# A change to a kernel

A Trainium2 kernel in Tile. Each change is traced through the code before it is run; then its result is given, and at the end why.

## The inputs

The reference program's inputs, by name, type and shape:

~~~text
x: float32 [6250, 128]
src: int32 [100000]
dst: int32 [100000]
edge_attr_16: float32 [100000, 16]
L0_gnn_Wk: float32 [128, 128]
L0_gnn_bk: float32 [128]
L0_gnn_Wq: float32 [128, 128]
L0_gnn_bq: float32 [128]
L0_gnn_Wv: float32 [128, 128]
L0_gnn_bv: float32 [128]
L0_gnn_Wa: float32 [128, 128]
L0_gnn_ba: float32 [128]
L0_gnn_rel_att: float32 [8, 16, 16]
L0_gnn_rel_msg: float32 [8, 16, 16]
L0_gnn_rel_pri: float32 [8]
L0_gnn_skip: float32 [1]
L1_gnn_We: float32 [16, 128]
L1_gnn_be: float32 [128]
L1_gnn_W1: float32 [4, 128, 128]
L1_gnn_b1: float32 [4, 128]
L1_gnn_W2: float32 [4, 128, 128]
L1_gnn_b2: float32 [4, 128]
L1_gnn_gamma: float32 [4, 128]
L1_gnn_beta: float32 [4, 128]
L2_gnn_W1: float32 [128, 128]
L2_gnn_b1: float32 [128]
L2_gnn_W2: float32 [128, 128]
L2_gnn_b2: float32 [128]
L3_gnn_W: float32 [128, 128]
L3_gnn_W_self: float32 [128, 128]
~~~

## The kernel

This version passes the check below. Parts that the changes do not touch are left out, as marked.

~~~python
from contextlib import ExitStack
import concourse.bass as bass
import concourse.tile as tile
from concourse import mybir
from concourse.masks import make_identity
from concourse._compat import with_exitstack
F32 = mybir.dt.float32
I32 = mybir.dt.int32
AF = mybir.ActivationFunctionType
ALU = mybir.AluOpType
AX = mybir.AxisListType
PSUM = bass.MemoryType.PSUM
DRAM = bass.MemoryType.DRAM
P = 128
N = 6250
E = 100000
D = 128
NB = 49
NFULL = N // P
NTAIL = N - NFULL * P
H = 8
DK = D // H
EC = 16
LAYERS = 4
LN_EPS = 1e-5
BIG = 1e30
G = 2
GS = G * P
GSHIFT = GS.bit_length() - 1
Q = 4
NT = -(-((E + NB * (GS - 1)) // GS * G) // 8) * 8
NG = NT // G
NO = NT // 8
PE_, EPP = 125, E // 125
# ... lines 35 to 41 stand in the diff
    ident = const.tile([P, P], F32)
    make_identity(nc, ident)
    col = const.tile([P, P], F32)
    nc.gpsimd.iota(col, pattern=[[1, P]], base=0, channel_multiplier=0,
                   allow_small_or_imprecise_dtypes=True)
    ones = const.tile([P, 1], F32)
    nc.vector.memset(ones, 1.0)
    def row_bcast(v, name, n):
        t = const.tile([P, n], F32, name=name)
        nc.sync.dma_start(t, bass.AP(tensor=v.tensor, offset=v.offset, ap=[[0, P], [1, n]]))
        return t
    x_sb = const.tile([P, NB, D], F32)
    h_sb = const.tile([P, NB, D], F32)
    src_sb = const.tile([P, NT], I32)
    lo_sb = const.tile([P, NT], F32)
    gblk = const.tile([1, NG], I32)
    deg = const.tile([P, NB], F32)
    stats = const.tile([P, NB, 2], F32)
    rstd = const.tile([P, NB, 1], F32)
    nc.vector.memset(x_sb[:, NFULL, :], 0.0)
    nc.sync.dma_start(x_sb[:, :NFULL, :],
                      a["x"][:NFULL * P, :].rearrange("(b p) f -> p b f", p=P))
    nc.sync.dma_start(x_sb[:NTAIL, NFULL, :], a["x"][NFULL * P:, :])
    rec_d = dram.tile([NT * P, RW], I32, name="rec_d")
    rec_view = rec_d.rearrange("(p t) w -> p t w", t=NT)
    def table(name):
        return dram.tile([NB * P, D], F32, name=name)
    def table_rows(t, c0, c1):
        return t[c0 * P:c1 * P, :].rearrange("(b p) f -> p b f", p=P)
    CHUNKS = [(c, min(c + 4, NB)) for c in range(0, NB, 4)]
    def sort_edges():
        with tc.tile_pool(name="sort", bufs=1) as sp, tc.tile_pool(name="sortw", bufs=3) as sw, \
                tc.tile_pool(name="sortp", bufs=1, space=PSUM) as pp:
            CH = 110
            pad = sp.tile([P, CH, RW], I32)
            nc.vector.memset(pad, 0)
            nc.vector.memset(pad[:, :, 1:2].bitcast(F32), -1.0)
            for c in range(0, NT, CH):
                nc.sync.dma_start(rec_view[:, c:c + CH, :], pad[:, :min(CH, NT - c), :])
            dst_i = sp.tile([PE_, EPP], I32)
            nc.sync.dma_start(dst_i, a["dst"].rearrange("(p j) -> p j", j=EPP))
            src_i = sp.tile([PE_, EPP], I32)
            nc.sync.dma_start(src_i, a["src"].rearrange("(p j) -> p j", j=EPP))
            rec = sp.tile([PE_, EPP, RW], I32)
            ea = a["edge_attr_16"].rearrange("(p j) w -> p j w", j=EPP)
            EH = EPP // 8
            for c in range(0, EPP, EH):
                part = sw.tile([PE_, EH, EC], F32, name="ea_part", bufs=2)
                nc.sync.dma_start(part, ea[:, c:c + EH, :])
                nc.scalar.copy(rec[:, c:c + EH, 2:].bitcast(F32), part)
            tmp_i = sp.tile([PE_, EPP], I32)
# ... lines 93 to 95 left out
            hi_i = sp.tile([PE_, EPP], I32)
            nc.vector.tensor_scalar(hi_i, dst_i, 7, None, op0=ALU.logical_shift_right)
            hi = sp.tile([PE_, EPP], F32)
            nc.vector.tensor_copy(hi, hi_i)
            cnt = sp.tile([PE_, NB], F32)
            for b in range(NB):
                m = sw.tile([PE_, EPP], F32, name="m")
                nc.vector.tensor_scalar(m, hi, float(b), None, op0=ALU.is_equal)
                nc.vector.tensor_reduce(cnt[:, b:b + 1], m, AX.X, ALU.add)
            rowi = sp.tile([P, 1], F32)
            nc.gpsimd.iota(rowi, pattern=[[0, 1]], base=0, channel_multiplier=1,
                           allow_small_or_imprecise_dtypes=True)
            before = sp.tile([P, P], F32)
            nc.vector.tensor_scalar(before, col, rowi, None, op0=ALU.is_gt)
            upto = sp.tile([P, P], F32)
            nc.vector.tensor_scalar(upto, col, rowi, None, op0=ALU.is_ge)
# ... lines 112 to 122 left out
            end = sp.tile([NB, 1], F32)
            nc.vector.tensor_copy(end, end_p)
            gi = sp.tile([NB, NG], F32)
            nc.gpsimd.iota(gi, pattern=[[1, NG]], base=0, channel_multiplier=0,
                           allow_small_or_imprecise_dtypes=True)
# ... lines 128 to 162 left out
        with tc.tile_pool(name="slots", bufs=2) as sp:
# ... lines 164 to 170 left out
    def inverse_roots(eps):
        nc.vector.tensor_scalar(rstd, stats[:, :, 1:2], eps, None, op0=ALU.add)
        nc.scalar.activation(rstd, rstd, AF.Sqrt)
        nc.vector.reciprocal(rstd, rstd)
    def block_stats(pool, src, b):
        st = pool.tile([P, 6], F32, name="bnst")
        nc.vector.bn_stats(st, src)
        nc.vector.bn_aggr(stats[:, b, :], st)
    def normalized(dst, src, b):
        nc.vector.tensor_scalar(dst, src, stats[:, b, 0:1], rstd[:, b, :],
                                op0=ALU.subtract, op1=ALU.mult)
    def ln_relu(pool, tab=None):
        for b in range(NB):
            block_stats(pool, x_sb[:, b, :], b)
        inverse_roots(LN_EPS)
        for c0, c1 in CHUNKS:
            for b in range(c0, c1):
                normalized(h_sb[:, b, :], x_sb[:, b, :], b)
            nc.scalar.activation(h_sb[:, c0:c1, :], h_sb[:, c0:c1, :], AF.Relu)
            if tab is not None:
                nc.sync.dma_start(table_rows(tab, c0, c1), h_sb[:, c0:c1, :])
    def transposed(pool, psum, src, c0, c1):
        pt = psum.tile([P, 4, P], F32, name="pt")
        for b in range(c0, c1):
            nc.tensor.transpose(pt[:, b - c0, :], src[:, b, :D], ident)
        t = pool.tile([P, 4, P], F32, name="hT")
        nc.scalar.copy(t[:, :c1 - c0, :], pt[:, :c1 - c0, :])
        return t
    def onehot(pool, t0):
        oh = pool.tile([P, Q, P], F32, name="oh")
        nc.vector.tensor_tensor(oh, col[:, None, :].to_broadcast([P, Q, P]),
                                lo_sb[:, t0:t0 + Q, None].to_broadcast([P, Q, P]), ALU.is_equal)
        return oh
    def gather(pool, tab, t0):
        xg = pool.tile([P, Q, D], F32, name="xg")
        for j in range(Q):
            nc.gpsimd.indirect_dma_start(
                out=xg[:, j, :], out_offset=None, in_=tab,
                in_offset=bass.IndirectOffsetOnAxis(ap=src_sb[:, t0 + j:t0 + j + 1], axis=0))
        return xg
    users = {}
    def block_of(engine, g):
        load = lambda: engine.value_load(gblk[0:1, g:g + 1], min_val=0, max_val=NB - 1)
        before = users.setdefault(engine.engine, [])
# ... lines 215 to 221 left out
        ps = psum.tile([P, Q // G, w], F32, name="agg")
# ... lines 223 to 232 left out
    def layer0():
        pre = "L0_gnn_"
        k_tab, v_tab = table("k_tab"), table("v_tab")
        with tc.tile_pool(name="l0", bufs=1) as lp:
# ... lines 237 to 243 left out
            with tc.tile_pool(name="l0q", bufs=1) as qp:
                q_sb = qp.tile([P, NB, D], F32)
                sc = qp.tile([P, NT, H], F32)
                with tc.tile_pool(name="l0w", bufs=1) as wp, \
                        tc.tile_pool(name="l0d", bufs=3) as dp, \
# ... lines 249 to 271 left out
                        pt = pp.tile([P, 4, P], F32, name="pt")
# ... lines 273 to 275 left out
                        pw = pp.tile([P, 3, D], F32, name="pq")
# ... lines 277 to 295 left out
                            pq = pp.tile([P, 3, D], F32, name="pq")
# ... lines 297 to 303 left out
                with tc.tile_pool(name="pa", bufs=3) as ep, \
                        tc.tile_pool(name="pam", bufs=2) as mp, \
# ... lines 306 to 309 left out
                        po = pp.tile([P, Q, P], F32, name="po")
                        for j in range(Q):
                            nc.tensor.transpose(po[:, j, :], oh[:, j, :], ident)
                        ohT = ep.tile([P, Q, P], F32, name="ohT")
# ... lines 314 to 316 left out
                        pq = pp.tile([P, Q, D], F32, name="pq")
# ... lines 318 to 324 left out
                        prod = ep.tile([P, Q, D], F32, name="prod")
# ... lines 326 to 353 left out
                        po = pp.tile([P, Q, P], F32, name="po")
                        for j in range(Q):
                            nc.tensor.transpose(po[:, j, :], oh[:, j, :], ident)
                        ohT = ep.tile([P, Q, P], F32, name="ohT")
# ... lines 358 to 368 left out
                        wv = ep.tile([P, Q, CW], F32, name="wv")
# ... lines 370 to 378 left out
            with tc.tile_pool(name="l0e", bufs=3) as dp, \
# ... lines 380 to 389 left out
                    po = pp.tile([P, 4, D], F32, name="po")
# ... lines 391 to 402 left out
    accp = ctx.enter_context(tc.tile_pool(name="accp", bufs=1))
    acc = accp.tile([P, NB, D], F32)
    def layer1():
        pre = "L1_gnn_"
        with tc.tile_pool(name="l1", bufs=1) as lp:
# ... lines 408 to 423 left out
            with tc.tile_pool(name="l1r", bufs=2) as rp, \
# ... lines 425 to 432 left out
                    pt = pp.tile([P, 4, P], F32, name="pt")
# ... lines 434 to 438 left out
            for l in range(LAYERS):
# ... lines 440 to 451 left out
                        ev = ep.tile([P, Q, D], F32, name="ev")
# ... lines 453 to 461 left out
                with tc.tile_pool(name="l1n", bufs=3) as dp, \
                        tc.tile_pool(name="l1np", bufs=2, space=PSUM) as pp:
                    for c0, c1 in CHUNKS:
                        n = c1 - c0
                        hT = transposed(dp, pp, acc, c0, c1)
                        p1 = pp.tile([P, 4, P], F32, name="p1")
# ... lines 468 to 470 left out
                        nc.scalar.activation(s[:, :n, :], p1[:, :n, :], AF.Silu,
                                             bias=b1[:, l:l + 1])
                        p2 = pp.tile([P, 4, D], F32, name="p2")
# ... lines 474 to 483 left out
                    for c0, c1 in CHUNKS:
# ... lines 485 to 487 left out
                        hc = h_sb[:, c0:c1, :]
# ... lines 489 to 497 left out
    layer1()
    def plain_pass(tab, name):
        with tc.tile_pool(name=name, bufs=3) as ep, \
                tc.tile_pool(name=name + "p", bufs=2, space=PSUM) as pp:
            for t0 in range(0, NT, Q):
                xg = gather(ep, tab, t0)
                oh = onehot(ep, t0)
                segment_add(pp, acc, t0, oh, xg, D)
    def layer2():
        pre = "L2_gnn_"
        with tc.tile_pool(name="l2", bufs=1) as lp:
            dinv = lp.tile([P, NB, 1], F32)
            nc.vector.tensor_scalar(dinv[:, :, 0], deg, 1.0, None, op0=ALU.add)
            nc.scalar.activation(dinv, dinv, AF.Sqrt)
            nc.vector.reciprocal(dinv, dinv)
            for l in (1, 2):
                w = lp.tile([P, D], F32, name=f"w{l}")
                nc.sync.dma_start(w, a[pre + f"W{l}"])
                bias = row_bcast(a[pre + f"b{l}"], f"l2b{l}", D)
                tab = table(f"l2_tab{l}")
                with tc.tile_pool(name=f"l2d{l}", bufs=3) as dp, \
                        tc.tile_pool(name=f"l2dp{l}", bufs=2, space=PSUM) as pp:
                    if l == 1:
                        ln_relu(dp)
                    for c0, c1 in CHUNKS:
                        hT = transposed(dp, pp, h_sb, c0, c1)
                        ph = pp.tile([P, 4, D], F32, name="ph")
                        for b in range(c0, c1):
                            nc.tensor.matmul(ph[:, b - c0, :], hT[:, b - c0, :], w,
                                             start=True, stop=True)
                        n = c1 - c0
                        nc.vector.tensor_tensor(acc[:, c0:c1, :], ph[:, :n, :],
                                                dinv[:, c0:c1, :].to_broadcast([P, n, D]),
                                                ALU.mult)
                        nc.sync.dma_start(table_rows(tab, c0, c1), acc[:, c0:c1, :])
                plain_pass(tab, f"l2e{l}")
                for c0, c1 in CHUNKS:
                    n = c1 - c0
                    hc = h_sb[:, c0:c1, :]
                    nc.vector.tensor_tensor(hc, acc[:, c0:c1, :],
                                            dinv[:, c0:c1, :].to_broadcast([P, n, D]), ALU.mult)
                    nc.vector.tensor_tensor(hc, hc, bias[:, None, :].to_broadcast([P, n, D]),
                                            ALU.add)
                    nc.scalar.activation(hc, hc, AF.Relu)
                    if l == 2:
                        nc.vector.tensor_tensor(x_sb[:, c0:c1, :], x_sb[:, c0:c1, :], hc, ALU.add)
    layer2()
    def layer3():
        pre = "L3_gnn_"
        with tc.tile_pool(name="l3", bufs=1) as lp:
            w = lp.tile([P, 2, D], F32)
            nc.sync.dma_start(w[:, 0, :], a[pre + "W"])
            nc.sync.dma_start(w[:, 1, :], a[pre + "W_self"])
            tab = table("l3_tab")
            with tc.tile_pool(name="l3d", bufs=3) as dp, \
                    tc.tile_pool(name="l3dp", bufs=2, space=PSUM) as pp:
                ln_relu(dp)
                for c0, c1 in CHUNKS:
                    n = c1 - c0
                    hT = transposed(dp, pp, h_sb, c0, c1)
                    ts = dp.tile([P, 4, D], F32, name="ts")
                    for b in range(c0, c1):
                        ph = pp.tile([P, 2, D], F32, name="ph")
                        nc.tensor.matmul(ph, hT[:, b - c0, :], w, start=True, stop=True)
                        nc.scalar.copy(ts[:, b - c0, :], ph[:, 0, :])
                        nc.vector.tensor_tensor(acc[:, b, :], ph[:, 1, :], x_sb[:, b, :], ALU.add)
                    nc.sync.dma_start(table_rows(tab, c0, c1), ts[:, :n, :])
            plain_pass(tab, "l3e")
            nc.sync.dma_start(out[:NFULL * P, :].rearrange("(b p) f -> p b f", p=P),
# ... lines 567 to 572 stand in the diff
                               "rel_msg", "rel_pri", "skip")]
    + ["L1_gnn_" + n for n in ("We", "be", "W1", "b1", "W2", "b2", "gamma", "beta")]
    + ["L2_gnn_" + n for n in ("W1", "b1", "W2", "b2")]
    + ["L3_gnn_" + n for n in ("W", "W_self")]
)
def kernel(**inputs):
    import numpy as _np
    import concourse.bacc as _bacc
    from concourse.bass_utils import run_bass_kernel_spmd as _run
    nc = _bacc.Bacc("TRN2", target_bir_lowering=False, num_devices=1)
    arrays, args = {}, {}
    for name in _INS:
        v = _np.ascontiguousarray(inputs[name])
        arrays[f"in_{name}"] = v
        args[name] = nc.dram_tensor(f"in_{name}", v.shape, mybir.dt.from_np(v.dtype),
                                    kind="ExternalInput").ap()
    out = nc.dram_tensor("out", (N, D), F32, kind="ExternalOutput").ap()
    with tile.TileContext(nc) as tc:
        gnn_stack(tc, args, out)
    r = _run(nc, [arrays], core_ids=[0])
    return r.results[0]["out"]
~~~

## The check

Each version is built for the chip and then run in the instruction-level simulator with its race detector on. The run must end, and the outputs must be finite and agree with the reference within bounds. A version can fail by a data race, a semaphore race, a deadlock, NaN or inf, wrong values, a read of memory that it has not written, or a refusal by the build. The simulator fills memory that was never written with NaN and refuses most reads of bytes that still belong to an earlier tile. Tile gives a tile its slot at its first write; tiles of one tag take their slots in the order in which the code first writes them, while other ready work may be reordered; a deadlock over slots is found when the kernel is built. The race detector takes semaphore waits and drains, with what follows from them, as order. Queue order serves between TensorE's matmuls and transposes, except in the row-tile case below; on another engine it does not order a compute instruction's write after an earlier compute instruction's read, whatever the distance. It also counts as data races, when nothing orders them, two engines on one PSUM bank and 32-partition quadrant, reads included; two matmuls from different row tiles of one tiling mode into one bank and quadrant; and two Pool instructions in which different Q7 cores both read or both write the same 16 partitions, the cores being counted from each operand's start partition. A wait on an engine's compute instruction covers its earlier compute instructions. Most reads of SBUF or PSUM bytes last written under another tensor's name are refused, padding included.

## Change 1, to the kernel above

~~~diff
--- before.py
+++ after.py
@@ -35,7 +35,7 @@
 RW = 2 + EC
 CW = D + H + 1
 @with_exitstack
-def gnn_stack(ctx: ExitStack, tc: tile.TileContext, a: dict, out: bass.AP):
+def general(ctx: ExitStack, tc: tile.TileContext, a: dict, out: bass.AP):
     nc = tc.nc
     const = ctx.enter_context(tc.tile_pool(name="const", bufs=1))
     dram = ctx.enter_context(tc.tile_pool(name="dram", bufs=1, space=DRAM))
@@ -567,6 +567,623 @@
                               acc[:, :NFULL, :])
             nc.sync.dma_start(out[NFULL * P:, :], acc[:NTAIL, NFULL, :])
     layer3()
+T = 784
+G4 = 4
+NG4 = T // G4
+GE = G4 * P
+EP = T * P
+NN = NB * P
+WMAX = NN - P
+PB = 16
+PN = PB * P
+PARTS = 4
+PT = T // PARTS
+CT = 14
+CW2 = CT * P
+CPP = PT // CT
+OFF = CW2 + 1
+K2 = 12
+DPAD = OFF + EP + CW2 + 2
+def node_rows(ap, b0, b1):
+    if b1 <= PB:
+        return ap[:PN, :].rearrange("(l b) f -> l b f", b=PB)[:, b0:b1, :]
+    return ap[b0 * P:b1 * P, :].rearrange("(b l) f -> l b f", l=P)
+def flag_irregular(tc, a, pool):
+    nc = tc.nc
+    dst = a["dst"]
+    R, C = 125, E // 125
+    d = pool.tile([R, C + 1], I32, name="fl_d")
+    nc.vector.memset(d[:, C:], N)
+    nc.sync.dma_start(d[:, :C], dst.rearrange("(p j) -> p j", j=C))
+    nc.scalar.dma_start(d[:R - 1, C:], dst[C:].rearrange("(p j) -> p j", j=C)[:, 0:1])
+    g = pool.tile([1, NG4, 2], I32, name="fl_g")
+    full = E // GE
+    for i, e in enumerate((0, GE - 1)):
+        nc.sync.dma_start(g[:, :full, i],
+                          dst[:full * GE].rearrange("(o g e) -> o g e", o=1, e=GE)[:, :, e])
+    nc.vector.tensor_copy(g[:, full, 0:1], g[:, full - 1, 1:2])
+    nc.scalar.dma_start(g[:, full, 0:1], dst[full * GE:full * GE + 1].rearrange("(o e) -> o e", o=1))
+    nc.scalar.dma_start(g[:, full, 1:2], dst[E - 1:E].rearrange("(o e) -> o e", o=1))
+    nch = T // CT
+    c = pool.tile([1, nch, 2], I32, name="fl_c")
+    for i, e in enumerate((0, CW2 - 1)):
+        nc.scalar.dma_start(c[:, :nch - 1, i],
+                            dst[:(nch - 1) * CW2].rearrange("(o g e) -> o g e", o=1, e=CW2)[:, :, e])
+    nc.sync.dma_start(c[:, nch - 1, 0:1], dst[(nch - 1) * CW2:(nch - 1) * CW2 + 1].rearrange("(o e) -> o e", o=1))
+    nc.sync.dma_start(c[:, nch - 1, 1:2], dst[E - 1:E].rearrange("(o e) -> o e", o=1))
+    bad = pool.tile([R, C], F32, name="fl_bad")
+    nc.vector.tensor_tensor(bad, d[:, :C], d[:, 1:], ALU.is_gt)
+    cnt = pool.tile([P, 3], F32, name="fl_cnt")
+    nc.vector.memset(cnt, 0.0)
+    nc.vector.tensor_reduce(cnt[:R, 0:1], bad, AX.X, ALU.max)
+    gs = pool.tile([1, NG4], F32, name="fl_gs")
+    nc.vector.tensor_tensor(gs, g[:, :, 1], g[:, :, 0], ALU.subtract)
+    nc.vector.tensor_scalar(gs, gs, float(P - 1), None, op0=ALU.is_gt)
+    nc.vector.tensor_reduce(cnt[0:1, 1:2], gs, AX.X, ALU.max)
+    cs = pool.tile([1, nch], F32, name="fl_cs")
+    nc.vector.tensor_tensor(cs, c[:, :, 1], c[:, :, 0], ALU.is_equal)
+    nc.vector.tensor_reduce(cnt[0:1, 2:3], cs, AX.X, ALU.max)
+    one = pool.tile([P, 1], F32, name="fl_one")
+    nc.vector.memset(one, 1.0)
+    tot = pool.tile([1, 1], F32, name="fl_tot")
+    flag = pool.tile([1, 1], I32, name="fl")
+    with tc.tile_pool(name="flp", bufs=1, space=PSUM) as pp:
+        ps = pp.tile([1, 3], F32, name="fl_ps")
+        nc.tensor.matmul(ps, one, cnt, start=True, stop=True)
+        nc.vector.tensor_reduce(tot, ps, AX.X, ALU.add)
+        nc.vector.tensor_scalar(flag, tot, 0.0, None, op0=ALU.is_gt)
+    return flag
+@with_exitstack
+def fast(ctx: ExitStack, tc: tile.TileContext, a: dict, out: bass.AP):
+    nc = tc.nc
+    BF16 = mybir.dt.bfloat16
+    const = ctx.enter_context(tc.tile_pool(name="f_const", bufs=1))
+    dram = ctx.enter_context(tc.tile_pool(name="f_dram", bufs=1, space=DRAM))
+    psum = ctx.enter_context(tc.tile_pool(name="f_ps", bufs=2, space=PSUM))
+    wk = ctx.enter_context(tc.tile_pool(name="f_wk", bufs=3))
+    def bank(tag, shape, bufs=2):
+        return psum.tile(shape, F32, name=tag, bufs=bufs)
+    ident = const.tile([P, P], F32, name="ident")
+    make_identity(nc, ident)
+    col = const.tile([P, P], F32, name="col")
+    nc.gpsimd.iota(col, pattern=[[1, P]], base=0, channel_multiplier=0,
+                   allow_small_or_imprecise_dtypes=True)
+    rowi = const.tile([P, 1], F32, name="rowi")
+    nc.gpsimd.iota(rowi, pattern=[[0, 1]], base=0, channel_multiplier=1,
+                   allow_small_or_imprecise_dtypes=True)
+    shift = {}
+    for s in (H, -H):
+        shift[s] = const.tile([P, P], F32, name=f"shift{'u' if s > 0 else 'd'}")
+        nc.vector.tensor_scalar(shift[s], col, rowi, float(s), op0=ALU.subtract, op1=ALU.is_equal)
+    def row_bcast(v, name, n, pool=const):
+        t = pool.tile([P, n], F32, name=name)
+        nc.sync.dma_start(t, bass.AP(tensor=v.tensor, offset=v.offset, ap=[[0, P], [1, n]]))
+        return t
+    x_sb = const.tile([P, NB, D], F32, name="x_sb")
+    acc = const.tile([P, NN], F32, name="acc")
+    stats = const.tile([P, NB, 2], F32, name="stats")
+    rstd = const.tile([P, NB, 1], F32, name="rstd")
+    src_row = const.tile([P, T], I32, name="src_row")
+    rel = const.tile([P, T], F32, name="rel")
+    w_i = const.tile([1, NG4], I32, name="w_i")
+    cnts = const.tile([P, NG4], F32, name="cnts")
+    CHUNKS = [(c, min(c + 4, NB)) for c in range(0, NB, 4)]
+    def cols(t, b0, b1):
+        if b1 <= PB:
+            return t[:, :PN].rearrange("f (l b) -> f b l", b=PB)[:, b0:b1, :]
+        return t[:, b0 * P:b1 * P].rearrange("f (b l) -> f b l", l=P)
+    srcp = dram.tile([EP], I32, name="srcp")
+    dstp = dram.tile([DPAD], I32, name="dstp")
+    def load_x():
+        nc.vector.memset(x_sb[:, NFULL, :], 0.0)
+        nc.sync.dma_start(x_sb[:, :PB, :], node_rows(a["x"], 0, PB))
+        nc.scalar.dma_start(x_sb[:, PB:NFULL, :], node_rows(a["x"], PB, NFULL))
+        nc.sync.dma_start(x_sb[:NTAIL, NFULL, :], a["x"][NFULL * P:, :])
+    def load_edges():
+        row = lambda ap: ap.rearrange("(o e) -> o e", o=1)
+        nc.sync.dma_start(srcp[:E].rearrange("(p j) -> p j", j=800),
+                          a["src"].rearrange("(p j) -> p j", j=800))
+        nc.scalar.dma_start(dstp[OFF:OFF + E].rearrange("(p j) -> p j", j=800),
+                            a["dst"].rearrange("(p j) -> p j", j=800))
+        with tc.tile_pool(name="f_ld", bufs=1) as lp:
+            neg = lp.tile([1, OFF], I32, name="negpad")
+            nc.vector.memset(neg, -1)
+            nc.scalar.dma_start(row(dstp[:OFF]), neg)
+            z = lp.tile([1, EP - E], I32, name="zpad")
+            nc.vector.memset(z, 0)
+            nc.sync.dma_start(row(srcp[E:]), z)
+            big = lp.tile([1, DPAD - OFF - E], I32, name="bigpad")
+            nc.vector.memset(big, N)
+            nc.scalar.dma_start(row(dstp[OFF + E:]), big)
+            TR = 112
+            tmp = lp.tile([P, T], F32, name="srcf")
+            dstf = lp.tile([P, T], F32, name="dstf")
+            for ap, o in ((srcp[:], tmp), (dstp[OFF:OFF + EP], dstf)):
+                raw = lp.tile([TR, T // TR, P], I32, name="raw", bufs=2)
+                nc.sync.dma_start(raw, ap.rearrange("(k q e) -> q k e", q=TR, e=P))
+                rf = lp.tile([TR, T // TR, P], F32, name="rf", bufs=2)
+                nc.vector.tensor_copy(rf, raw)
+                for k in range(0, T // TR, 4):
+                    n = min(4, T // TR - k)
+                    pt = bank("pt", [P, 4, P])
+                    for i in range(n):
+                        nc.tensor.transpose(pt[:, i, :TR], rf[:, k + i, :], ident[:TR, :TR])
+                    nc.scalar.copy(o[:, k * TR:(k + n) * TR].rearrange("p (k q) -> p k q", q=TR),
+                                   pt[:, :n, :TR])
+            nc.vector.tensor_copy(src_row, tmp)
+            w_b = lp.tile([P, NG4], I32, name="w_b")
+            nc.sync.dma_start(w_b, bass.AP(tensor=dstp.tensor, offset=dstp.offset + OFF,
+                                           ap=[[0, P], [GE, NG4]]))
+            nc.vector.tensor_scalar(w_b, w_b, float(WMAX), None, op0=ALU.min)
+            nc.vector.tensor_copy(w_i, w_b[0:1, :])
+            nc.vector.tensor_tensor(rel.rearrange("p (g t) -> p g t", t=G4),
+                                    dstf.rearrange("p (g t) -> p g t", t=G4),
+                                    w_b[:, :, None].to_broadcast([P, NG4, G4]), ALU.subtract)
+            wl = const.tile([P, NG4], F32, name="wl")
+            nc.vector.tensor_scalar(wl, w_b, rowi, None, op0=ALU.add)
+        return wl
+    def inverse_roots(eps=LN_EPS):
+        nc.vector.tensor_scalar(rstd, stats[:, :, 1:2], eps, None, op0=ALU.add)
+        nc.scalar.activation(rstd, rstd, AF.Sqrt)
+        nc.vector.reciprocal(rstd, rstd)
+    def block_stats(src, b):
+        st = wk.tile([P, 6], F32, name="bnst", bufs=4)
+        nc.vector.bn_stats(st, src)
+        nc.vector.bn_aggr(stats[:, b, :], st)
+    def normalized(dst, src, b):
+        nc.vector.tensor_scalar(dst, src, stats[:, b, 0:1], rstd[:, b, :],
+                                op0=ALU.subtract, op1=ALU.mult)
+    def ln_relu(tab=None):
+        for b in range(NB):
+            block_stats(x_sb[:, b, :], b)
+        inverse_roots()
+        for c0, c1 in CHUNKS:
+            for b in range(c0, c1):
+                normalized(h_sb[:, b, :], x_sb[:, b, :], b)
+            nc.scalar.activation(h_sb[:, c0:c1, :], h_sb[:, c0:c1, :], AF.Relu)
+            if tab is not None:
+                nc.sync.dma_start(node_rows(tab, c0, c1), h_sb[:, c0:c1, :])
+    def transposed(src, c0, c1, base=0):
+        pt = bank("pt", [P, 4, P])
+        for b in range(c0, c1):
+            nc.tensor.transpose(pt[:, b - c0, :], src[:, b - base, :], ident)
+        t = wk.tile([P, 4, P], F32, name="hT", tag="k2", bufs=K2)
+        nc.scalar.copy(t[:, :c1 - c0, :], pt[:, :c1 - c0, :])
+        return t
+    users = {}
+    def windows(engine, g):
+        load = lambda: nc.values_load_multi_w_load_instructions(
+            w_i[0:1, g:g + 4], engines=[engine.engine], min_val=0, max_val=WMAX,
+            skip_runtime_bounds_check_because="the windows are clamped to this range")[1]
+        before = users.setdefault(engine.engine, [])
+        if len(before) < 8:
+            return load()
+        with tc.issue_after(before[-8]):
+            return load()
+    def used(engine, i):
+        users[engine.engine].append(i.ins)
+    def gather(tab, g, w, name):
+        t = wk.tile([P, G4, w], F32, name=name, tag="k4" if w > D else "k2",
+                    bufs=4 if w > D else K2)
+        for j in range(G4):
+            c = g * G4 + j
+            nc.gpsimd.indirect_dma_start(
+                out=t[:, j, :], out_offset=None, in_=tab[:],
+                in_offset=bass.IndirectOffsetOnAxis(ap=src_row[:, c:c + 1], axis=0))
+        return t
+    def onehot(g):
+        oh = wk.tile([P, G4, P], F32, name="oh", tag="k2", bufs=K2)
+        nc.vector.tensor_tensor(oh, col[:, None, :].to_broadcast([P, G4, P]),
+                                rel[:, g * G4:(g + 1) * G4, None].to_broadcast([P, G4, P]),
+                                ALU.is_equal)
+        return oh
+    def scatter(g, msg, w):
+        oh = onehot(g)
+        ps = bank("agg", [P, P])
+        for j in range(G4):
+            nc.tensor.matmul(ps, msg[:, j, :], oh[:, j, :], start=(j == 0), stop=(j == G4 - 1))
+        av = acc[:, bass.ds(w, P)]
+        used(nc.vector, nc.vector.tensor_tensor(av, av, ps, ALU.add))
+    load_x()
+    wl = load_edges()
+    def layer0():
+        pre = "L0_gnn_"
+        kv_tab = dram.tile([NN, 2 * D], F32, name="kv_tab")
+        q_tab = dram.tile([NN, D], F32, name="q_tab")
+        v_d = dram.tile([P, T, D], F32, name="v_d")
+        with tc.tile_pool(name="f_l0", bufs=1) as lp:
+            wa = lp.tile([P, D], F32, name="wa")
+            with tc.tile_pool(name="f_l0w", bufs=1) as wp:
+                w_all = wp.tile([P, 3, D], F32, name="w_all")
+                b_all = wp.tile([P, 3, D], F32, name="b_all")
+                pri = row_bcast(a[pre + "rel_pri"], "pri", H, wp)
+                nc.vector.tensor_scalar(pri, pri, 1.0 / float(DK) ** 0.5, None, op0=ALU.mult)
+                wq = wp.tile([P, D], F32, name="wq")
+                nc.sync.dma_start(wq, a[pre + "Wq"])
+                bq = row_bcast(a[pre + "bq"], "bq", D, wp)
+                pri_b = pri[:, :, None].to_broadcast([P, H, DK])
+                for o, s in ((w_all, wq), (b_all, bq)):
+                    nc.vector.tensor_tensor(o[:, 0, :].rearrange("p (h d) -> p h d", h=H),
+                                            s.rearrange("p (h d) -> p h d", h=H), pri_b,
+                                            ALU.mult)
+                for i, (w, r) in enumerate((("k", "rel_att"), ("v", "rel_msg"))):
+                    bd = wp.tile([P, D], F32, name=f"bd{w}")
+                    nc.vector.memset(bd, 0.0)
+                    for h in range(H):
+                        s = slice(h * DK, (h + 1) * DK)
+                        nc.sync.dma_start(bd[s, s], a[pre + r][h])
+                    w0 = wp.tile([P, D], F32, name=f"w0{w}")
+                    nc.sync.dma_start(w0, a[pre + "W" + w])
+                    b0 = wp.tile([P, 1], F32, name=f"b0{w}")
+                    nc.sync.dma_start(b0, a[pre + "b" + w].rearrange("(p o) -> p o", o=1))
+                    pt = bank("pt", [P, 4, P])
+                    nc.tensor.transpose(pt[:, 0, :], w0, ident)
+                    w0t = wp.tile([P, D], F32, name=f"w0t{w}")
+                    nc.scalar.copy(w0t, pt[:, 0, :])
+                    pw = bank("pq", [P, 4, P])
+                    nc.tensor.matmul(pw[:, 0, :], w0t, bd, start=True, stop=True)
+                    nc.tensor.matmul(pw[:, 1, :], b0.to_broadcast([P, P]), bd,
+                                     start=True, stop=True)
+                    nc.scalar.copy(w_all[:, 1 + i, :], pw[:, 0, :])
+                    nc.scalar.copy(b_all[:, 1 + i, :], pw[:, 1, :])
+                gate = row_bcast(a[pre + "skip"], "gate", 1, wp)
+                nc.scalar.activation(gate, gate, AF.Sigmoid)
+                beta = wp.tile([P, 1], F32, name="beta")
+                nc.vector.tensor_scalar(beta, gate, -1.0, 1.0, op0=ALU.mult, op1=ALU.add)
+                nc.sync.dma_start(wa, a[pre + "Wa"])
+                nc.vector.tensor_scalar(wa, wa, gate, None, op0=ALU.mult)
+                ba = row_bcast(a[pre + "ba"], "ba", D, wp)
+                nc.vector.tensor_scalar(ba, ba, gate, None, op0=ALU.mult)
+                for b in range(NB):
+                    block_stats(x_sb[:, b, :], b)
+                inverse_roots()
+                for c0, c1 in CHUNKS:
+                    n = c1 - c0
+                    hc = wk.tile([P, 4, D], F32, name="hc", tag="k2", bufs=K2)
+                    for b in range(c0, c1):
+                        normalized(hc[:, b - c0, :], x_sb[:, b, :], b)
+                    nc.scalar.activation(hc[:, :n, :], hc[:, :n, :], AF.Relu)
+                    hT = transposed(hc, c0, c1, c0)
+                    kvs = wk.tile([P, 4, 2 * D], F32, name="kvs", tag="k4", bufs=4)
+                    qs = wk.tile([P, 4, D], F32, name="qs", tag="k2", bufs=K2)
+                    for b in range(c0, c1):
+                        pq = bank("pq", [P, 3, D])
+                        nc.tensor.matmul(pq, hT[:, b - c0, :], w_all, start=True, stop=True)
+                        nc.vector.tensor_tensor(qs[:, b - c0, :], pq[:, 0, :], b_all[:, 0, :], ALU.add)
+                        nc.vector.tensor_tensor(
+                            kvs[:, b - c0, :].rearrange("p (i f) -> p i f", i=2), pq[:, 1:, :],
+                            b_all[:, 1:, :], ALU.add)
+                    nc.sync.dma_start(node_rows(kv_tab, c0, c1), kvs[:, :n, :])
+                    nc.scalar.dma_start(node_rows(q_tab, c0, c1), qs[:, :n, :])
+                    xc = x_sb[:, c0:c1, :]
+                    nc.vector.scalar_tensor_tensor(xc, hc[:, :n, :], beta, xc,
+                                                   op0=ALU.mult, op1=ALU.add)
+                    nc.vector.tensor_tensor(xc, xc, ba[:, None, :].to_broadcast([P, n, D]), ALU.add)
+            nc.vector.memset(acc, 0.0)
+            NCH = T // CT
+            sc = lp.tile([P, CT, NCH + 2, H], F32, name="sc")
+            nc.vector.memset(sc[:, :, 0, :], 0.0)
+            nc.vector.memset(sc[:, :, NCH + 1, :], 0.0)
+            def scores(g, w, drow):
+                kv = gather(kv_tab, g, 2 * D, "kv")
+                qw = wk.tile([P, D], F32, name="qw", bufs=4)
+                used(nc.sync, nc.sync.dma_start(qw, q_tab[bass.ds(w, P), :]))
+                nc.scalar.dma_start(v_d[:, g * G4:(g + 1) * G4, :], kv[:, :, D:])
+                ohT = wk.tile([P, GE], F32, name="ohT", tag="k2", bufs=K2)
+                nc.vector.tensor_scalar(ohT, drow, wl[:, g:g + 1], None, op0=ALU.is_equal,
+                                        op1=ALU.add, accum_out=cnts[:, g:g + 1])
+                pq = bank("pq", [P, G4, D])
+                for j in range(G4):
+                    nc.tensor.matmul(pq[:, j, :], ohT[:, j * P:(j + 1) * P], qw,
+                                     start=True, stop=True)
+                prod = wk.tile([P, G4, D], F32, name="prod", tag="k2", bufs=K2)
+                nc.vector.tensor_tensor(prod, pq, kv[:, :, :D], ALU.mult)
+                t, end = g * G4, (g + 1) * G4
+                while t < end:
+                    c, i = t // CT, t % CT
+                    n = min(end - t, CT - i)
+                    j = t - g * G4
+                    nc.vector.tensor_reduce(
+                        sc[:, i:i + n, 1 + c, :],
+                        prod[:, j:j + n, :].rearrange("p t (h d) -> p t h d", h=H), AX.X, ALU.add)
+                    t += n
+            def softmax(k, att):
+                e0 = k * PT * P
+                with tc.tile_pool(name=f"f_sm{k}", bufs=1) as sp:
+                    raw = sp.tile([P, CW2 + 2], I32, name="raw")
+                    nc.sync.dma_start(raw, bass.AP(
+                        tensor=dstp.tensor, offset=dstp.offset + e0,
+                        ap=[[CW2, CPP + 2], [0, H], [1, CW2 + 2]]))
+                    neg = sp.tile([P, CW2 + 1], F32, name="neg")
+                    nc.vector.tensor_tensor(neg, raw[:, :CW2 + 1], raw[:, 1:], ALU.subtract)
+                    cont = raw.bitcast(F32)[:, :CW2]
+                    nc.vector.tensor_scalar(cont, neg[:, :CW2], 0.0, None, op0=ALU.is_equal)
+                    nc.vector.tensor_scalar(neg, neg, BIG, None, op0=ALU.mult)
+                    first, last = neg[:, :CW2], neg[:, 1:]
+                    s = sp.tile([P, CW2], F32, name="s")
+                    sc4 = sc[:, :, k * CPP:(k + 1) * CPP + 2, :].rearrange("p i j h -> p i (j h)")
+                    for i in range(0, CT, 4):
+                        n = min(4, CT - i)
+                        pt = bank("pt", [P, 4, P])
+                        for q in range(n):
+                            nc.tensor.transpose(pt[:, q, :], sc4[:, i + q, :], ident)
+                        nc.scalar.copy(s[:, i * P:(i + n) * P], pt[:, :n, :])
+                    def carried(o, flags, v, back, op0, op1, empty):
+                        r = (lambda t: t[:, ::-1]) if back else (lambda t: t)
+                        nc.vector.tensor_tensor_scan(r(o), r(flags), r(v), empty, op0, op1)
+                        end = o[:, 0:1] if back else o[:, CW2 - 1:]
+                        pc = bank("carry", [P, 1], 1)
+                        nc.tensor.matmul(pc, shift[-H if back else H], end, start=True, stop=True)
+                        c = sp.tile([P, 1], F32, name="c", bufs=2)
+                        nc.vector.tensor_copy(c, pc)
+                        nc.vector.tensor_tensor_scan(r(o), r(flags), r(v), c, op0, op1)
+                    f = sp.tile([P, CW2], F32, name="f")
+                    m = sp.tile([P, CW2], F32, name="m")
+                    carried(f, first, s, False, ALU.add, ALU.max, -BIG)
+                    carried(m, last, f, True, ALU.add, ALU.max, -BIG)
+                    nc.vector.tensor_tensor(s, s, m, ALU.subtract)
+                    nc.scalar.activation(s, s, AF.Exp)
+                    carried(f, cont, s, False, ALU.mult, ALU.add, 0.0)
+                    carried(m, last, f, True, ALU.add, ALU.max, -BIG)
+                    nc.vector.reciprocal(m, m)
+                    nc.vector.tensor_tensor(s, s, m, ALU.mult)
+                    att4 = att.rearrange("p (j i) h -> p i j h", i=CT)
+                    for i in range(0, CT, 4):
+                        n = min(4, CT - i)
+                        pt = bank("pt", [P, 4, P])
+                        for q in range(n):
+                            nc.tensor.transpose(pt[:, q, :], s[:, (i + q) * P:(i + q + 1) * P],
+                                                ident)
+                            nc.scalar.copy(att4[:, i + q, :, :],
+                                           pt[:, q, H:-H].rearrange("p (j h) -> p j h", h=H))
+            def values(g, w, att, t):
+                v = wk.tile([P, G4, D], F32, name="v", tag="k2", bufs=K2)
+                nc.sync.dma_start(v, v_d[:, g * G4:(g + 1) * G4, :])
+                v4 = v.rearrange("p t (h d) -> p (t h) d", h=H)
+                at = att[:, t:t + G4, :].rearrange("p t h -> p (t h)")
+                nc.vector.tensor_tensor(v4, v4, at[:, :, None].to_broadcast([P, G4 * H, DK]),
+                                        ALU.mult)
+                scatter(g, v, w)
+            def part_scores(k, n):
+                for g in range(k, k + n):
+                    if g % 4 == 0:
+                        part_scores.ws = windows(nc.sync, g)
+                        dr = lp.tile([P, 4 * GE], I32, name="drow", bufs=2)
+                        nc.sync.dma_start(dr, bass.AP(
+                            tensor=dstp.tensor, offset=dstp.offset + OFF + g * GE,
+                            ap=[[0, P], [1, 4 * GE]]))
+                        part_scores.dr = dr
+                    i = g % 4
+                    scores(g, part_scores.ws[i], part_scores.dr[:, i * GE:(i + 1) * GE])
+            def part_values(k, att):
+                for g in range(k * PT // G4, (k + 1) * PT // G4):
+                    if g % 4 == 0 or g == k * PT // G4:
+                        part_values.wv = windows(nc.vector, g // 4 * 4)
+                    values(g, part_values.wv[g % 4], att, g * G4 - k * PT)
+            done = 0
+            for k in range(PARTS):
+                n = min(NG4, -(-((k + 1) * PT + CT) // G4))
+                part_scores(done, n - done)
+                done = n
+                att = lp.tile([P, PT, H], F32, name="att", bufs=2)
+                softmax(k, att)
+                part_values(k, att)
+            for c0, c1 in CHUNKS:
+                n = c1 - c0
+                po = bank("pq", [P, 4, D])
+                av = cols(acc, c0, c1)
+                for b in range(n):
+                    nc.tensor.matmul(po[:, b, :], av[:, b, :], wa, start=True, stop=True)
+                xc = x_sb[:, c0:c1, :]
+                nc.vector.tensor_tensor(xc, xc, po[:, :n, :], ALU.add)
+    layer0()
+    late = ctx.enter_context(tc.tile_pool(name="f_late", bufs=1))
+    h_sb = late.tile([P, NB, D], F32, name="h_sb")
+    degT = late.tile([P, NN], F32, name="degT")
+    def degrees():
+        nc.vector.memset(degT, 0.0)
+        for g in range(NG4):
+            if g % 4 == 0:
+                ws = windows(nc.vector, g)
+            ps = bank("agg", [P, P])
+            nc.tensor.matmul(ps, cnts[:, g:g + 1].to_broadcast([P, P]), ident,
+                             start=True, stop=True)
+            dv = degT[:, bass.ds(ws[g % 4], P)]
+            used(nc.vector, nc.vector.tensor_tensor(dv, dv, ps, ALU.add))
+    def layer1():
+        pre = "L1_gnn_"
+        ea_d = dram.tile([P, T, D], F32, name="ea_d")
+        tabs = [dram.tile([NN, D], F32, name=f"x_tab{i}") for i in range(2)]
+        with tc.tile_pool(name="f_l1", bufs=1) as lp:
+            with tc.tile_pool(name="f_l1e", bufs=1) as ep:
+                we = ep.tile([P, 8, D], F32, name="we")
+                nc.vector.memset(we, 0.0)
+                for j in range(8):
+                    nc.sync.dma_start(we[j * EC:(j + 1) * EC, j, :], a[pre + "We"])
+                be = row_bcast(a[pre + "be"], "be", D, ep)
+                eav = a["edge_attr_16"]
+                for t0 in range(0, T, 8):
+                    r = wk.tile([P, 8, EC], F32, name="ea_r", bufs=4)
+                    full = min(8, E // P - t0)
+                    if full < 8:
+                        nc.vector.memset(r, 0.0)
+                    if full > 0:
+                        nc.scalar.dma_start(r[:, :full, :], eav[t0 * P:(t0 + full) * P, :].rearrange(
+                            "(t e) c -> e t c", e=P))
+                    if full < 8:
+                        tail = E - E // P * P
+                        nc.scalar.dma_start(r[:tail, full, :], eav[E // P * P:, :])
+                    pt = bank("pt", [P, 4, P])
+                    nc.tensor.transpose(pt[:, 0, :], r.rearrange("p t c -> p (t c)"), ident)
+                    rT = wk.tile([P, P], F32, name="ea_rT")
+                    nc.scalar.copy(rT, pt[:, 0, :])
+                    for j in range(0, 8, 4):
+                        pe = bank("pq", [P, 4, D])
+                        nc.tensor.matmul(pe, rT, we[:, j:j + 4, :], start=True, stop=True)
+                        ev = wk.tile([P, 4, D], F32, name="ea_v", tag="k2", bufs=K2)
+                        nc.vector.tensor_tensor(ev, pe, be[:, None, :].to_broadcast([P, 4, D]),
+                                                ALU.add)
+                        nc.scalar.activation(ev, ev, AF.Silu)
+                        nc.sync.dma_start(ea_d[:, t0 + j:t0 + j + 4, :], ev)
+            w1 = lp.tile([P, LAYERS, D], F32, name="w1")
+            nc.sync.dma_start(w1, a[pre + "W1"].rearrange("l i o -> i l o"))
+            w2 = lp.tile([P, LAYERS, D], F32, name="w2")
+            nc.sync.dma_start(w2, a[pre + "W2"].rearrange("l i o -> i l o"))
+            b1 = lp.tile([P, LAYERS], F32, name="b1")
+            nc.sync.dma_start(b1, a[pre + "b1"].rearrange("l o -> o l"))
+            b2 = row_bcast(a[pre + "b2"], "b2", LAYERS * D, lp)
+            gamma = row_bcast(a[pre + "gamma"], "gamma", LAYERS * D, lp)
+            beta = row_bcast(a[pre + "beta"], "beta", LAYERS * D, lp)
+            ln_relu(tabs[0])
+            degrees()
+            for l in range(LAYERS):
+                ls = slice(l * D, (l + 1) * D)
+                for c0, c1 in CHUNKS:
+                    pt = bank("pt", [P, 4, P])
+                    for b in range(c0, c1):
+                        nc.tensor.transpose(pt[:, b - c0, :], h_sb[:, b, :], ident)
+                    nc.scalar.copy(cols(acc, c0, c1), pt[:, :c1 - c0, :])
+                tab = tabs[l % 2]
+                for g in range(NG4):
+                    if g % 4 == 0:
+                        wv = windows(nc.vector, g)
+                    xg = gather(tab, g, D, "xg")
+                    ev = wk.tile([P, G4, D], F32, name="ev", tag="k2", bufs=K2)
+                    nc.sync.dma_start(ev, ea_d[:, g * G4:(g + 1) * G4, :])
+                    nc.vector.tensor_tensor(ev, ev, xg, ALU.add)
+                    nc.scalar.activation(ev, ev, AF.Relu)
+                    scatter(g, ev, wv[g % 4])
+                last = l == LAYERS - 1
+                for c0, c1 in CHUNKS:
+                    n = c1 - c0
+                    p1 = bank("pq", [P, 4, P])
+                    nc.tensor.matmul(p1[:, :n, :], w1[:, l, :], cols(acc, c0, c1),
+                                     start=True, stop=True)
+                    s = wk.tile([P, 4, P], F32, name="hT", tag="k2", bufs=K2)
+                    nc.scalar.activation(s[:, :n, :], p1[:, :n, :], AF.Silu, bias=b1[:, l:l + 1])
+                    p2 = bank("pt", [P, 4, D])
+                    for b in range(n):
+                        nc.tensor.matmul(p2[:, b, :], s[:, b, :], w2[:, l, :],
+                                         start=True, stop=True)
+                    y = h_sb[:, c0:c1, :]
+                    nc.vector.tensor_tensor(y, y, p2[:, :n, :], ALU.add)
+                    nc.vector.tensor_tensor(y, y, b2[:, None, ls].to_broadcast([P, n, D]), ALU.add)
+                    for b in range(c0, c1):
+                        block_stats(h_sb[:, b, :], b)
+                inverse_roots()
+                for c0, c1 in CHUNKS:
+                    n = c1 - c0
+                    for b in range(c0, c1):
+                        normalized(h_sb[:, b, :], h_sb[:, b, :], b)
+                    hc = h_sb[:, c0:c1, :]
+                    nc.vector.tensor_tensor(hc, hc, gamma[:, None, ls].to_broadcast([P, n, D]),
+                                            ALU.mult)
+                    nc.vector.tensor_tensor(hc, hc, beta[:, None, ls].to_broadcast([P, n, D]),
+                                            ALU.add)
+                    if last:
+                        nc.vector.tensor_tensor(x_sb[:, c0:c1, :], x_sb[:, c0:c1, :], hc, ALU.add)
+                    else:
+                        nc.sync.dma_start(node_rows(tabs[(l + 1) % 2], c0, c1), hc)
+    layer1()
+    def plain_pass(tab):
+        for g in range(NG4):
+            if g % 4 == 0:
+                wv = windows(nc.vector, g)
+            scatter(g, gather(tab, g, D, "xg"), wv[g % 4])
+    def layer2():
+        pre = "L2_gnn_"
+        with tc.tile_pool(name="f_l2", bufs=1) as lp:
+            nc.vector.tensor_scalar(degT, degT, 1.0, None, op0=ALU.add)
+            nc.scalar.activation(degT, degT, AF.Sqrt)
+            nc.vector.reciprocal(degT, degT)
+            dinv = lp.tile([P, NB, 1], F32, name="dinv")
+            for c0, c1 in CHUNKS:
+                pt = bank("pt", [P, 4, P])
+                dv = cols(degT, c0, c1)
+                for b in range(c0, c1):
+                    nc.tensor.transpose(pt[:, b - c0, :], dv[:, b - c0, :], ident)
+                nc.scalar.copy(dinv[:, c0:c1, :], pt[:, :c1 - c0, 0:1])
+            ln_relu()
+            for l in (1, 2):
+                w = lp.tile([P, D], F32, name=f"w{l}")
+                nc.sync.dma_start(w, a[pre + f"W{l}"])
+                bias = lp.tile([P, 1], F32, name=f"l2b{l}")
+                nc.sync.dma_start(bias, a[pre + f"b{l}"].rearrange("(p o) -> p o", o=1))
+                tab = dram.tile([NN, D], F32, name=f"l2_tab{l}")
+                for c0, c1 in CHUNKS:
+                    n = c1 - c0
+                    hT = transposed(h_sb, c0, c1)
+                    ph = bank("pq", [P, 4, D])
+                    for b in range(n):
+                        nc.tensor.matmul(ph[:, b, :], hT[:, b, :], w, start=True, stop=True)
+                    t = wk.tile([P, 4, D], F32, name="t", tag="k2", bufs=K2)
+                    nc.vector.tensor_tensor(t[:, :n, :], ph[:, :n, :],
+                                            dinv[:, c0:c1, :].to_broadcast([P, n, D]), ALU.mult)
+                    nc.sync.dma_start(node_rows(tab, c0, c1), t[:, :n, :])
+                    pt = bank("pt", [P, 4, P])
+                    nc.tensor.matmul(pt[:, :n, :], w, hT[:, :n, :], start=True, stop=True)
+                    nc.vector.tensor_tensor(cols(acc, c0, c1), pt[:, :n, :], cols(degT, c0, c1),
+                                            ALU.mult)
+                plain_pass(tab)
+                for c0, c1 in CHUNKS:
+                    n = c1 - c0
+                    o = wk.tile([P, 4, P], F32, name="o", tag="k2", bufs=K2)
+                    nc.vector.tensor_tensor(o[:, :n, :], cols(acc, c0, c1), cols(degT, c0, c1),
+                                            ALU.mult)
+                    nc.scalar.activation(o[:, :n, :], o[:, :n, :], AF.Relu, bias=bias)
+                    pt = bank("pt", [P, 4, P])
+                    for b in range(n):
+                        nc.tensor.transpose(pt[:, b, :], o[:, b, :], ident)
+                    if l == 1:
+                        nc.scalar.copy(h_sb[:, c0:c1, :], pt[:, :n, :])
+                    else:
+                        nc.vector.tensor_tensor(x_sb[:, c0:c1, :], x_sb[:, c0:c1, :],
+                                                pt[:, :n, :], ALU.add)
+    layer2()
+    def layer3():
+        pre = "L3_gnn_"
+        with tc.tile_pool(name="f_l3", bufs=1) as lp:
+            w = lp.tile([P, 2, D], F32, name="w3")
+            nc.sync.dma_start(w[:, 0, :], a[pre + "W"])
+            nc.sync.dma_start(w[:, 1, :], a[pre + "W_self"])
+            tab = dram.tile([NN, D], F32, name="l3_tab")
+            ln_relu()
+            for c0, c1 in CHUNKS:
+                n = c1 - c0
+                hT = transposed(h_sb, c0, c1)
+                t = wk.tile([P, 4, D], F32, name="t", tag="k2", bufs=K2)
+                ph = bank("pq", [P, 4, D])
+                po = bank("pt", [P, 4, D])
+                for b in range(n):
+                    nc.tensor.matmul(ph[:, b, :], hT[:, b, :], w[:, 0, :], start=True, stop=True)
+                for b in range(n):
+                    nc.tensor.matmul(po[:, b, :], hT[:, b, :], w[:, 1, :], start=True, stop=True)
+                nc.scalar.copy(t[:, :n, :], ph[:, :n, :])
+                nc.sync.dma_start(node_rows(tab, c0, c1), t[:, :n, :])
+                nc.vector.tensor_tensor(x_sb[:, c0:c1, :], x_sb[:, c0:c1, :], po[:, :n, :], ALU.add)
+            nc.vector.memset(acc, 0.0)
+            plain_pass(tab)
+            for c0, c1 in CHUNKS:
+                n = c1 - c0
+                pt = bank("pt", [P, 4, P])
+                av = cols(acc, c0, c1)
+                for b in range(n):
+                    nc.tensor.transpose(pt[:, b, :], av[:, b, :], ident)
+                xc = x_sb[:, c0:c1, :]
+                nc.vector.tensor_tensor(xc, xc, pt[:, :n, :], ALU.add)
+                full = min(c1, NFULL)
+                if full > c0:
+                    nc.sync.dma_start(node_rows(out, c0, full), x_sb[:, c0:full, :])
+            nc.sync.dma_start(out[NFULL * P:, :], x_sb[:NTAIL, NFULL, :])
+    layer3()
+def gnn_stack(tc: tile.TileContext, a: dict, out: bass.AP):
+    nc = tc.nc
+    with tc.tile_pool(name="flag", bufs=1) as pool:
+        irregular = nc.values_load(flag_irregular(tc, a, pool), min_val=0, max_val=1)
+        with tc.If(irregular < 1) as cmp:
+            fast(tc, a, out)
+        with cmp.Else():
+            general(tc, a, out)
 _INS = (
     ["x", "src", "dst", "edge_attr_16"]
     + ["L0_gnn_" + n for n in ("Wk", "bk", "Wq", "bq", "Wv", "bv", "Wa", "ba", "rel_att",
~~~

### Trace

1. Hunks.
- Hunk 1 renames the old kernel to `general`.
- Hunk 2 adds constants (T=784 edge tiles, G4=4, NG4=196, PARTS=4, PT=196, CT=14, OFF=1793), `flag_irregular`, `fast`, and a `gnn_stack` that loads a flag and puts `fast` and `general` in the two arms of `tc.If`.
- New pools: flag, flp, f_const, f_dram, f_ps (tags pt, agg, pq, carry), f_wk (k2, k4 and small tags), f_ld, f_l0, f_l0w, f_sm{k}, f_late, f_l1, f_l1e, f_l2, f_l3.

2. Flag: is every byte read written first?
- `d` column 800 is memset on all 125 rows. The DMA fills columns 0..799, and `dst[800:]` gives 99200/800 = 124 rows, equal to `d[:R - 1, C:]`.
- `full` = 195, so `g[:, :195, i]` takes 195 values. Row 195 gets a copy and then two DMAs at edges 99840 and 99999.
- For `c`, nch=56; entries 0..54 come strided and entry 55 starts at 98560.
- `cnt` is memset before its partial writes.
- The matmul is [128,1] by [128,3] into one [1,3] PSUM tile, and VectorE reads it. All is written.

3. PSUM. pt 2, agg 2, pq 2 and carry 1 make 7 banks of 8; the largest shape [128,4,128] fp32 is exactly 2 KiB. flp closes before `fast` opens, and f_ps closes with `fast` before `general`. No bank holds two interleaved start groups: each `scatter` group owns its `agg` tile, and other matmuls use start and stop together on disjoint columns.

4. SBUF at the fullest point of `fast`, inside `softmax`, in bytes padded to 32.
- f_const: four [P,P] tiles 2048, rowi 32, x_sb and acc 50176, stats 416, rstd 224, src_row and rel 6272, w_i, cnts and wl 2400. That is 61568.
- flag: 3232+1568+448+3200+32+800+224+96 = 9600.
- f_wk: k2 24576, k4 16384, bnst 128, qw 2048, ea_r 2048, ea_rT 1536. That is 46720.
- f_l0: wa 512, sc 14*58*32 = 25984, drow 16384, att 12544. That is 55424.
- f_sm: 7200+7200+3*7168+64 = 35968.
- The total is 209280, against about 208 KiB. It fits by about 3,500 bytes. Layer 1 adds f_late (50176) and small weights to about 118 KB, which is far lower. For `general` with 9600 bytes more, the total cannot be formed because lines are left out.

5. Node layout. Blocks 0..15 hold node l*16+b, the rest b*128+l. Chunks step by 4, so 12..16 ends at `PB` and 16..20 starts after it; no chunk straddles. `cols` uses the same mapping on feature-major tiles. The last chunk 48..49 has 106 real rows; the others come from `nc.vector.memset(x_sb[:, NFULL, :], 0.0)`. Tables have 6272 rows, all written.

6. Edge padding. srcp gets 100000 real plus 352 zeros. dstp gets 1793 of -1, the real ones, then 103939-1793-100000 = 2146 values of 6250, so it is fully covered. The transposes take 7 slices of 112 rows; pieces k=0..3 and k=4..6 fill columns 0..783. Pad edges have rel = 6250-w: with w clamped to 6144 that is 106, a padding node; with a smaller window the one-hot is either a padding node or zero.

7. Are windows in range? `w_i` is clamped to 6144, so `bass.ds(w, P)` ends at 6272 = NN. The flag demands a span of at most 127 per 512 edges. `windows` reads g..g+3, last 192..195 of 196. `issue_after(before[-8])` holds a load behind an earlier use on its own engine; that use was recorded earlier, so no backward edge exists.

8. Scores by part. The first call covers groups 0..52, then to 102, 151, and min(196,200)=196. The second starts at g=53 with the `dr` of g=52; drow has two buffers and the next one is written at 56, so it is live. Part 0 needs chunks -1..14; chunk 14 ends at tile 210, within 53*4=212. Row 0 of `sc` and row 57 are memset. The split at a chunk edge (g=3: tiles 12,13 then 14,15) uses n=2 and n=2.

9. Softmax indexing. Partition j*8+h reads dstp at e0+j*1792, hence edge (14k+j-1)*1792+x-1. For k=3, j=15 the read ends at 75264+26880+1794=103938, inside DPAD. `cont` overwrites `raw` after `neg` was computed from it, within the same tile, so Tile orders it.
- Could the carry be wrong? shift[H] gives out[m]=end[m-8]. A single carry suffices if no destination fills a whole chunk, and the `cs` flag rejects that.
- The first and last halo rows receive a carry of 0, but only `H:-H` is copied to `att`, and the halo ends facing the interior come from the -BIG first pass.
- Can the reciprocal see zero? An interior segment contains exp(0)=1. In a halo row the false maximum 0 would need scores below about -87 to underflow, which is unlikely for normalized input.

10. `raw` is [128,1794] while its source AP is [16,8,1794]. Element counts agree and the partition walk is on the DRAM side. Whether the DMA builder accepts unequal ranks is not shown; likewise the 1-D `dram.tile([EP], I32)` and the reversed slice `t[:, ::-1]`. The Trainium skill does not say; these remain builder risks.

11. Operand legality. In `fast`, GpSimd's compute and DMAs are only iota, identity and indirect DMA, never PSUM. DVE products with PSUM have one PSUM input. SBUF inputs of two-input ops start at partition 0, in line with the VectorE page's warning on differing quadrants. `accum_out=cnts` writes fp32 counts, with op1 as the reduction. Casting copies are engine ops, not HWDGE DMAs.

12. Slots of k2 (12). Scores write ohT then prod; values write v then oh; layer 1 writes xg, ev, oh; each is consumed within its group or chunk. No group holds more than a few and none waits for a later tile, so no cycle appears. k4 holds kvs, then kv, one per step.

13. Layers 1 to 3.
- Edge attributes: t0=776 has full=5, a memset of `r`, and a tail of 32 rows. `we` is block diagonal with zeros.
- Degrees: `cnts` broadcast against ident gives counts along the free axis, RMW by VectorE under Tile.
- Layer 2: dinv per node by transpose; acc = W^T h^T times degT matches the table rows plus the self loop.
- Layer 3: x + W_self h + sum equals `general`'s formula; output chunks stop at 48, then 106 tail rows.
- Layer 1's update in `general` is mostly left out, so its algebra cannot be compared line by line.

14. Forecast. No certain fault was found. The riskiest new access is the overlapping halo read of dstp into `raw`, closed in range by `DPAD = OFF + EP + CW2 + 2` and in content by the pad DMAs. The point summed in step 4 fits by about 3.5 KiB. What remains is builder refusal (rank mismatch, space in `general`) and then values. A pass is the likelier result.

Verdict before the run: it passes the check (chance of passing: 66 in 100).

### Result

The version produced NaN or inf.

~~~text
NonfiniteError: m_2448 has 2 nonfinite elements, 0.0008719308035714285%
~~~

## Trying a fix

2 / 229376 is 0.000872 per cent, and 229376 is P * CW2, so `m_2448` is the `m` of `softmax`; its only possible source of inf is `nc.vector.reciprocal(m, m)` on a vanished sum. Step 9 named the mechanism and dismissed it. `shift` supplies no source to rows 0 to 7 forward or 120 to 127 backward, so `c` is 0 there. In the max passes that is a false maximum for a destination cut by the halo's outer end. If all its visible scores are far below 0, every `Exp` underflows. The added `nc.vector.tensor_copy(c, pc)` lets this in. The repair must supply `empty` where no source row exists: -BIG for max, 0.0 for the sum. Clamping the denominator would keep the false maximum.

~~~diff
--- before.py
+++ after.py
@@ -652,8 +652,11 @@
     nc.gpsimd.iota(rowi, pattern=[[0, 1]], base=0, channel_multiplier=1,
                    allow_small_or_imprecise_dtypes=True)
-    shift = {}
+    shift, miss = {}, {}
     for s in (H, -H):
         shift[s] = const.tile([P, P], F32, name=f"shift{'u' if s > 0 else 'd'}")
         nc.vector.tensor_scalar(shift[s], col, rowi, float(s), op0=ALU.subtract, op1=ALU.is_equal)
+        miss[s] = const.tile([P, 1], F32, name=f"miss{'u' if s > 0 else 'd'}")
+        nc.vector.tensor_scalar(miss[s], rowi, -1.0 if s > 0 else 1.0,
+                                float(-H if s > 0 else P - H - 1), op0=ALU.mult, op1=ALU.is_gt)
     def row_bcast(v, name, n, pool=const):
         t = pool.tile([P, n], F32, name=name)
@@ -916,5 +919,7 @@
                         nc.tensor.matmul(pc, shift[-H if back else H], end, start=True, stop=True)
                         c = sp.tile([P, 1], F32, name="c", bufs=2)
-                        nc.vector.tensor_copy(c, pc)
+                        nc.vector.tensor_scalar(c, miss[-H if back else H], empty, None,
+                                                op0=ALU.mult)
+                        nc.vector.tensor_tensor(c, c, pc, ALU.add)
                         nc.vector.tensor_tensor_scan(r(o), r(flags), r(v), c, op0, op1)
                     f = sp.tile([P, CW2], F32, name="f")
~~~

Rows without a source now start both max scans at -BIG, so each visible segment's maximum is one of its own scores and contributes exp(0) = 1; no reciprocal sees zero. Rows with a source add zero to the old carry. Two more constants cost 64 bytes of the about 3,500 that step 4 left, and the extra VectorE writes stay in tracked tiles. The main risk is a later fault in values or races which the early inf hid. Chance of passing: 70 in 100.

The patched version passed the check.

The run confirms that the stated repair removes the nonfinite elements and exposes no second fault; the patched version was not run on a chip. It does not show which of the two edges was hit. The patch cures the false maximum at both, and the windowed path stays whole. The `ALU.max` carry is called three times, not twice: the third call spreads the sums, and there the old start of 0 was harmless, since a sum of exponentials is never negative. It gives up 64 bytes and one more VectorE instruction per carry, which in the `ALU.add` pass only adds zero. No other printed carry needs mending.

## Why change 1 failed

A value carried into a scan from nowhere must be the neutral element of that scan's operation. A matmul against a shift matrix gives 0 in the rows whose source would lie outside the matrix. Zero is neutral for `ALU.add`, but not for `ALU.max` over scores that may all be negative.

The false maximum takes effect only where the flag at the halo's outer end is 0, that is, where a segment is cut there; elsewhere the flag of about -1e30 or lower removes it. Before the change no printed line carried a segment maximum through such a matmul.

The inf comes from the kernel's arithmetic, not from unwritten memory. Whether it reaches the result is not shown: `H:-H` drops the halo's columns, but `s` then holds 0·inf = NaN and passes through `nc.tensor.transpose` beside the rows that are kept.

The trace in hindsight. Step 9 reached the exact place and dismissed it. It noted that the first and last halo rows "receive a carry of 0" and that "the false maximum 0 would need scores below about -87 to underflow, which is unlikely for normalized input". Nothing printed bounds the scores. The input is normalized, but q and k then pass through `Wq`, `Wk`, `rel_att` and `rel_pri`, whose sizes no printed line limits.

The step also leaned on `H:-H` discarding the halo. The inf exists in `m` before that copy, and the message names the intermediate tile, so the check does not wait for the outputs.

The code showed the defect without knowing the data: the first scan starts from `empty`, which is `-BIG` for max, while the second starts from a matmul result that is 0 in eight partitions. The two starts disagree; the data decide only whether a sum vanishes.

The space total of step 4, 209280 bytes, and the part counts of step 8 recount correctly. The patched version adds 64 bytes to that total and still fits. The builder refusals feared in step 10 did not occur.

To carry over. When a shift by matmul carries scan state across partitions, check the rows with no source: they receive 0, which is neutral for add but not for max over values that may all be negative. Do not dismiss an underflow by a guess at input size, even in rows that are later discarded: the check inspects intermediates.
